# A change to a kernel

A Trainium2 kernel in Tile for eight cores. Each change is traced through the code before it is run; then its result is given, and at the end why.

## The inputs

From the reference program:

~~~python
kernel_name = 'mk_decoder_preln_d1_seqx_r8_bb8fcf'
~~~

The reference program's inputs, by name, type and shape, before any split over the cores:

~~~text
x: bfloat16 [4, 256, 256]
ctx_2048: bfloat16 [4, 256, 256]
L0_attn_Wq: bfloat16 [256, 2048]
L0_attn_Wk: bfloat16 [256, 512]
L0_attn_Wv: bfloat16 [256, 512]
L0_attn_Wo: bfloat16 [2048, 256]
L0_attn_gq: bfloat16 [128]
L0_attn_gk: bfloat16 [128]
L0_xattn_Wq: bfloat16 [256, 256]
L0_xattn_bq: bfloat16 [256]
L0_xattn_Wkv: bfloat16 [256, 512]
L0_xattn_bkv: bfloat16 [512]
L0_xattn_Wp: bfloat16 [256, 256]
L0_xattn_bp: bfloat16 [256]
L0_ffn_w1: bfloat16 [682, 256]
L0_ffn_w3: bfloat16 [682, 256]
L0_ffn_w2: bfloat16 [256, 682]
~~~

## The kernel

This version passes the check below. Lines that stand in the diff are not repeated here, as marked.

~~~python
import math
from concourse import bass, mybir
F32 = mybir.dt.float32
BF = mybir.dt.bfloat16
F16 = mybir.dt.float16
ALU = mybir.AluOpType
# ... lines 7 to 12 stand in the diff
        "ctx_2048": (("core_a", "core_b"), "hbm", None),
    }
def kernel(tc, ins, outs):
    nc = tc.nc
    V, S, G, T, SY = nc.vector, nc.scalar, nc.gpsimd, nc.tensor, nc.sync
    groups = [list(range(8))]
    pid = nc.partition_id()
    own = (pid % 2) * 128
# ... lines 21 to 92 stand in the diff
            V.bn_stats(out=st[:], in_=xin)
            V.bn_aggr(out=mv[:], in_=st[:])
# ... lines 95 to 214 stand in the diff
                S.activation(out=pr[:, hh, :], in_=pS[:, 256 * hh:256 * hh + 256], func=ACTF.Exp,
                             scale=qrs[:, h:h + 1], bias=nb[:, h:h + 1], accum_out=sums[:, h:h + 1])
            V.reciprocal(out=rsum[:, sl], in_=sums[:, sl])
            for hh in range(4):
# ... lines 219 to 251 stand in the diff
        V.tensor_tensor(out=osc[:], in0=hsw[:], in1=sw[:, 1:2], op=ALU.mult)
# ... lines 253 to 409 stand in the diff
        with tc.collective(replica_groups=groups, shared_outs=[every[:]], sems=1) as cc:
            (recv,) = cc.sems
            cc.remote_dma_broadcast_einops(every[:], y[:], remote_sem=recv, repeat="R p f -> S p R f")
            cc.wait_inc(recv, 16, acquire=[every[:]])
        SY.dma_start(out=outs[0][:, :, :].rearrange("b (t p) d -> p (b t) d", p=128), in_=every[:])
~~~

## The check

Each version is built for the chip and then run in the instruction-level simulator with its race detector on. The run must end, and the outputs must be finite and agree with the reference within bounds. A version can fail by a data race, a semaphore race, a deadlock, NaN or inf, wrong values, a read of memory that it has not written, or a refusal by the build. The simulator fills memory that was never written with NaN and refuses most reads of bytes that still belong to an earlier tile. Tile gives a tile its slot at its first write; tiles of one tag take their slots in the order in which the code first writes them, while other ready work may be reordered; a deadlock over slots is found when the kernel is built.

## Change 1, to the kernel above

~~~diff
--- before.py
+++ after.py
@@ -7,6 +7,7 @@
 ACTF = mybir.ActivationFunctionType
 AX = mybir.AxisListType
 MAGIC = 12582912.0
+NW = 682 * 256
 def input_shard_spec():
     return {
         "x": (("core_a", "core_b"), None, None),
@@ -21,72 +22,92 @@
     with (
         tc.sbuf_pool(name="cst", bufs=1) as cst,
         tc.sbuf_pool(name="wk", bufs=2) as wk,
-        tc.psum_pool(name="ps1", bufs=2) as ps1,
-        tc.psum_pool(name="ps2", bufs=3) as ps2,
+        tc.psum_pool(name="psa", bufs=2) as psa,
+        tc.psum_pool(name="psb", bufs=3) as psb,
+        tc.psum_pool(name="psc", bufs=1) as psc,
     ):
-        def P1(dt=F32):
-            n = 512 if dt == F32 else 1024
-            return ps1.tile([128, n], dt, name="p1", tag="p1")
-        def P2():
-            return ps2.tile([128, 1024], F32, name="p2", tag="p2")
+        def PA():
+            return psa.tile([128, 1024], F32, name="pa", tag="pa")
+        def PB(dt=F32):
+            return psb.tile([128, 512 if dt == F32 else 1024], dt, name="pb", tag="pb")
+        def PC():
+            return psc.tile([128, 512], F32, name="pc", tag="pc")
+        S.preload_act_table_set("natural_log_exp_and_others")
+        ones = cst.tile([128, 128], BF, name="ones")
+        V.memset(ones[:], 1.0)
+        ident = cst.tile([128, 128], BF, name="ident")
+        G.affine_select(out=ident[:], in_=ones[:], pattern=[[-1, 128]], compare_op=ALU.is_equal,
+                        fill=0.0, base=0, channel_multiplier=1)
         def load(eng, name, shape, src, dt=BF):
             t = cst.tile(shape, dt, name=name)
             eng.dma_start(out=t[:], in_=src)
             return t
         x_sb = load(SY, "x_sb", [128, 2, 256], ins["x"][0].rearrange("(t p) d -> p t d", p=128))
         ctx_sb = load(S, "ctx_sb", [128, 256], ins["ctx_2048"][0])
+        wk_sb = load(SY, "wk_sb", [128, 2, 512], ins["L0_attn_Wk"].rearrange("(k p) n -> p k n", p=128))
         wkv_x = load(S, "wkv_x", [128, 2, 512], ins["L0_xattn_Wkv"].rearrange("(k p) n -> p k n", p=128))
-        wk_sb = load(SY, "wk_sb", [128, 2, 512], ins["L0_attn_Wk"].rearrange("(k p) n -> p k n", p=128))
-        wv_sb = load(SY, "wv_sb", [128, 2, 512], ins["L0_attn_Wv"].rearrange("(k p) n -> p k n", p=128))
-        wq_sb = load(SY, "wq_sb", [128, 2, 2048], ins["L0_attn_Wq"].rearrange("(k p) n -> p k n", p=128))
-        brow = cst.tile([128, 1024], BF, name="brow")
-        G.memset(brow[:], 0.0)
-        G.dma_start(out=brow[0:1, 0:512], in_=ins["L0_xattn_bkv"][None, :])
-        G.dma_start(out=brow[0:1, 512:768], in_=ins["L0_xattn_bq"][None, :])
-        G.dma_start(out=brow[0:1, 768:1024], in_=ins["L0_xattn_bp"][None, :])
+        wq_d = ins["L0_attn_Wq"].rearrange("(k p) n -> p k n", p=128)
+        wq_g = []
+        for g in range(4):
+            wq_g.append(load(SY, f"wq{g}", [128, 2, 512], wq_d[:, :, 512 * g:512 * g + 512]))
+        brow = cst.tile([1, 1024], BF, name="brow")
+        S.dma_start(out=brow[0:1, 0:512], in_=ins["L0_xattn_bkv"][None, :])
         gq = load(S, "gq", [128, 1], ins["L0_attn_gq"][:, None])
         gk = load(S, "gk", [128, 1], ins["L0_attn_gk"][:, None])
+        wv_sb = load(S, "wv_sb", [128, 2, 512], ins["L0_attn_Wv"].rearrange("(k p) n -> p k n", p=128))
+        wsh = cst.tile([64, 3, 341], BF, name="wsh")
+        names = ("L0_ffn_w1", "L0_ffn_w3", "L0_ffn_w2")
+        for i, nm in enumerate(names):
+            SY.dma_start(out=wsh[:, i, :],
+                         in_=ins[nm][:, :].flatten().rearrange("(p f) -> p f", f=341)[bass.ds(pid * 64, 64), :])
         x_own = load(SY, "x_own", [128, 256], ins["x"][0, bass.ds(own, 128), :])
         wo_sb = load(SY, "wo_sb", [128, 16, 256], ins["L0_attn_Wo"].rearrange("(h p) n -> p h n", p=128))
+        SY.dma_start(out=brow[0:1, 512:768], in_=ins["L0_xattn_bq"][None, :])
+        SY.dma_start(out=brow[0:1, 768:1024], in_=ins["L0_xattn_bp"][None, :])
         xwq = load(SY, "xwq", [128, 2, 256], ins["L0_xattn_Wq"].rearrange("(k p) n -> p k n", p=128))
-        xwp = load(SY, "xwp", [128, 2, 256], ins["L0_xattn_Wp"].rearrange("(k p) n -> p k n", p=128))
         wraw = cst.tile([128, 3, 1536], BF, name="wraw")
-        G.memset(wraw[:], 0.0)
-        for i, nm in enumerate(("L0_ffn_w1", "L0_ffn_w3")):
+        w2v = wraw[:, 2, :].rearrange("p (k n) -> p k n", k=2)
+        V.memset(wraw[:, 0:2, 1280:1536], 0.0)
+        V.memset(w2v[:, :, 682:768], 0.0)
+        for i, nm in enumerate(names[:2]):
             SY.dma_start(out=wraw[:, i, 0:1280].rearrange("p (b d) -> p b d", b=5),
                          in_=ins[nm][0:640].rearrange("(b p) d -> p b d", p=128))
             SY.dma_start(out=wraw[0:42, i, 1280:1536], in_=ins[nm][640:682])
-        w2v = wraw[:, 2, :].rearrange("p (k n) -> p k n", k=2)
         SY.dma_start(out=w2v[:, :, 0:682], in_=ins["L0_ffn_w2"].rearrange("(k p) n -> p k n", p=128))
-        ones = cst.tile([128, 128], BF, name="ones")
-        V.memset(ones[:], 1.0)
-        ones_f = cst.tile([128, 128], F32, name="ones_f")
-        V.memset(ones_f[:], 1.0)
-        ones_h = cst.tile([128, 1], F16, name="ones_h")
-        V.memset(ones_h[:], 1.0)
-        neg_h = cst.tile([128, 128], F16, name="neg_h")
-        V.memset(neg_h[:], -1024.0)
-        ident = cst.tile([128, 128], BF, name="ident")
-        G.affine_select(out=ident[:], in_=ones[:], pattern=[[-1, 128]], compare_op=ALU.is_equal,
-                        fill=0.0, base=0, channel_multiplier=1)
+        xwp = load(SY, "xwp", [128, 2, 256], ins["L0_xattn_Wp"].rearrange("(k p) n -> p k n", p=128))
         maskf = cst.tile([128, 384], BF, name="maskf")
         G.memset(maskf[:], 0.0)
         G.affine_select(out=maskf[:], in_=maskf[:], pattern=[[-1, 384]], compare_op=ALU.is_ge,
                         fill=-1.0e30, base=128, channel_multiplier=1)
-        bdm = cst.tile([128, 4, 128], BF, name="bdm")
-        V.memset(bdm[:], 0.0)
-        for j in range(4):
-            V.memset(bdm[32 * j:32 * j + 32, j, :], 1.0)
-        gqk = cst.tile([128, 1], F32, name="gqk")
-        V.tensor_tensor(out=gqk[:], in0=gq[:], in1=gk[:], op=ALU.mult)
-        epss = cst.tile([128, 3], F32, name="epss")
+        kpad = cst.tile([128, 16, 32], BF, name="kpad")
+        G.memset(kpad[:].rearrange("p a b -> p (a b)").bitcast(F32), 0.0)
+        G.memset(kpad[:, :, 16:19], 1.0)
+        mine = cst.tile([128, 778], BF, name="mine")
+        mstat = mine[:, 768:778].bitcast(F32)
+        V.memset(mstat, 0.0)
+        ident_h = cst.tile([128, 128], F16, name="ident_h")
+        G.tensor_copy(out=ident_h[:], in_=ident[:])
+        qbt = cst.tile([128, 4, 640], BF, name="qbt")
+        G.memset(qbt[:].rearrange("p a b -> p (a b)").bitcast(F32), 0.0)
+        qslot = qbt[:].rearrange("p g (j c) -> p g j c", c=160)
+        quarter = cst.tile([1, 128], BF, name="quarter")
+        V.memset(quarter[:], 0.25)
+        ones_f = cst.tile([128, 128], F32, name="ones_f")
+        G.memset(ones_f[:], 1.0)
+        ones_h = cst.tile([128, 1], F16, name="ones_h")
+        V.memset(ones_h[:], 1.0)
+        neg_h = cst.tile([128, 128], F16, name="neg_h")
+        G.memset(neg_h[:], -1024.0)
+        gqks = cst.tile([128, 1], F32, name="gqks")
+        V.scalar_tensor_tensor(out=gqks[:], in0=gq[:], scalar=math.sqrt(128.0), in1=gk[:],
+                               op0=ALU.mult, op1=ALU.mult)
+        epss = cst.tile([128, 2], F32, name="epss")
         V.memset(epss[:, 0:1], 1e-5)
         V.memset(epss[:, 1:2], 128e-6)
-        V.memset(epss[:, 2:3], math.log(255.0))
-        def rsqrt(out, in_, which, scale=1.0):
-            S.activation(out=out, in_=in_, func=ACTF.Ln, bias=epss[:, which:which + 1], scale=scale)
+        def rsqrt(out, in_, which):
+            S.activation(out=out, in_=in_, func=ACTF.Ln, bias=epss[:, which:which + 1])
             S.activation(out=out, in_=out, func=ACTF.Exp, scale=-0.5)
-        def layernorm(xin, out_bf, sfx):
+        def layernorm(xin, out_bf):
             st = wk.tile([128, 6], F32, name="lnst")
             mv = wk.tile([128, 2], F32, name="lnmv")
             rs = wk.tile([128, 1], F32, name="lnrs")
@@ -95,120 +116,112 @@
             rsqrt(rs[:], mv[:, 1:2], 0)
             V.tensor_scalar(out=out_bf, in0=xin, scalar1=mv[:, 0:1], scalar2=rs[:],
                             op0=ALU.subtract, op1=ALU.mult)
-        pt = P1(BF)
-        for k in range(2):
-            T.transpose(pt[:, 128 * k:128 * k + 128], ctx_sb[:, 128 * k:128 * k + 128], ident[:])
-        ctxT = cst.tile([128, 2, 128], BF, name="ctxT")
-        V.tensor_copy(out=ctxT[:].rearrange("p a b -> p (a b)"), in_=pt[:, 0:256])
-        pkv = P1()
-        for k in range(2):
-            T.matmul(pkv[:], ctxT[:, k, :], wkv_x[:, k, :], start=(k == 0), stop=False)
-        T.matmul(pkv[:], ones[:], brow[:, 0:512], start=False, stop=True)
-        def quant16(src, dst, pre):
+        xnT = cst.tile([128, 2, 256], BF, name="xnT")
+        for t in range(2):
+            xn = wk.tile([128, 256], BF, name="xn")
+            layernorm(x_sb[:, t, :], xn[:])
+            pt = PB(BF)
+            for k in range(2):
+                T.transpose(pt[:, 128 * k:128 * k + 128], xn[:, 128 * k:128 * k + 128], ident[:])
+            V.tensor_copy(out=xnT[:, :, 128 * t:128 * t + 128],
+                          in_=pt[:, 0:256].rearrange("p (a b) -> p a b", a=2))
+        pk = PA()
+        kT = cst.tile([128, 4, 256], BF, name="kT")
+        for hf in range(2):
+            o = slice(512 * hf, 512 * hf + 512)
+            for g in (2 * hf, 2 * hf + 1):
+                for k in range(2):
+                    T.matmul(pk[:, 256 * g:256 * g + 256], wk_sb[:, k, 128 * g:128 * g + 128], xnT[:, k, :],
+                             start=(k == 0), stop=(k == 1))
+            ksq = wk.tile([128, 512], BF, name="ksq")
+            S.activation(out=ksq[:], in_=pk[:, o], func=ACTF.Square)
+            ks = PB()
+            T.matmul(ks[:], ones[:], ksq[:], start=True, stop=True)
+            krs = wk.tile([128, 512], F32, name="krs")
+            rsqrt(krs[:], ks[:], 1)
+            V.scalar_tensor_tensor(out=kT[:, 2 * hf:2 * hf + 2, :].rearrange("p a b -> p (a b)"), in0=pk[:, o],
+                                   scalar=gqks[:], in1=krs[:], op0=ALU.mult, op1=ALU.mult)
+        qT = cst.tile([128, 16, 128], BF, name="qT")
+        qsq = cst.tile([128, 16, 128], BF, name="qsq")
+        pss = PC()
+        for g in range(4):
+            pq = PB()
+            for hh in range(4):
+                for k in range(2):
+                    T.matmul(pq[:, 128 * hh:128 * hh + 128], wq_g[g][:, k, 128 * hh:128 * hh + 128],
+                             xnT[:, k, bass.ds(own, 128)], start=(k == 0), stop=(k == 1))
+            S.copy(out=qT[:, 4 * g:4 * g + 4, :].rearrange("p a b -> p (a b)"), in_=pq[:])
+            V.tensor_tensor(out=qsq[:, 4 * g:4 * g + 4, :], in0=qT[:, 4 * g:4 * g + 4, :],
+                            in1=qT[:, 4 * g:4 * g + 4, :], op=ALU.mult)
+            for h in range(4 * g, 4 * g + 4):
+                T.matmul(pss[:, h:h + 1], qsq[:, h, :], ones[:, 0:1], start=True, stop=True)
+        qrs = cst.tile([128, 16], F32, name="qrs")
+        rsqrt(qrs[:], pss[:, 0:16], 1)
+        v_sb = cst.tile([128, 2, 512], BF, name="v_sb")
+        pv = PA()
+        for t in range(2):
+            for k in range(2):
+                T.matmul(pv[:, 512 * t:512 * t + 512], xnT[:, k, 128 * t:128 * t + 128], wv_sb[:, k, :],
+                         start=(k == 0), stop=(k == 1))
+            S.copy(out=v_sb[:, t, :], in_=pv[:, 512 * t:512 * t + 512])
+        def quant16(src, dst):
             am = wk.tile([128, 16], F32, name="q_am")
             sc = wk.tile([128, 16], F32, name="q_sc")
             rc = wk.tile([128, 16], F32, name="q_rc")
             t = wk.tile([128, 16, 16], F32, name="q_t")
             V.tensor_reduce(out=am[:], in_=src, axis=AX.X, op=ALU.max, apply_absolute_value=True)
-            V.tensor_scalar(out=sc[:], in0=am[:], scalar1=pre / 127.0, scalar2=1e-8,
-                            op0=ALU.mult, op1=ALU.max)
+            V.tensor_scalar(out=sc[:], in0=am[:], scalar1=1.0 / 127.0, scalar2=1e-8, op0=ALU.mult, op1=ALU.max)
             V.reciprocal(out=rc[:], in_=sc[:])
-            if pre != 1.0:
-                V.tensor_scalar(out=rc[:], in0=rc[:], scalar1=pre, scalar2=None, op0=ALU.mult)
             V.tensor_tensor(out=t[:], in0=src, in1=rc[:].unsqueeze(2).to_broadcast([128, 16, 16]), op=ALU.mult)
             V.tensor_scalar(out=t[:], in0=t[:], scalar1=MAGIC, scalar2=-MAGIC, op0=ALU.add, op1=ALU.add)
-            V.tensor_tensor(out=dst, in0=t[:], in1=sc[:].unsqueeze(2).to_broadcast([128, 16, 16]), op=ALU.mult)
-        kpad = cst.tile([128, 16, 32], BF, name="kpad")
-        G.memset(kpad[:], 0.0)
-        G.memset(kpad[:, :, 16:19], 1.0)
-        quant16(pkv[:, 0:256].rearrange("p (h c) -> p h c", c=16), kpad[:, :, 0:16], 1.0)
+            return t, sc
+        pt = PB(BF)
+        for k in range(2):
+            T.transpose(pt[:, 128 * k:128 * k + 128], ctx_sb[:, 128 * k:128 * k + 128], ident[:])
+        ctxT = cst.tile([128, 2, 128], BF, name="ctxT")
+        V.tensor_copy(out=ctxT[:].rearrange("p a b -> p (a b)"), in_=pt[:, 0:256])
+        pkv = PB()
+        for k in range(2):
+            T.matmul(pkv[:], ctxT[:, k, :], wkv_x[:, k, :], start=(k == 0), stop=False)
+        T.matmul(pkv[:], ones[0:1, :], brow[0:1, 0:512], start=False, stop=True)
         vraw = wk.tile([128, 256], BF, name="vraw")
         S.copy(out=vraw[:], in_=pkv[:, 256:512])
-        mine = cst.tile([128, 768], BF, name="mine")
-        pt = P1(BF)
+        t16, s16 = quant16(pkv[:, 0:256].rearrange("p (h c) -> p h c", c=16), None)
+        V.tensor_tensor(out=kpad[:, :, 0:16], in0=t16[:], in1=s16[:].unsqueeze(2).to_broadcast([128, 16, 16]),
+                        op=ALU.mult)
+        pt = PB(BF)
         kflat = kpad[:].rearrange("p h c -> p (h c)")
+        for k in range(2):
+            T.transpose(pt[:, 512 + 128 * k:640 + 128 * k], vraw[:, 128 * k:128 * k + 128], ident[:])
         for g in range(4):
             T.transpose(pt[:, 128 * g:128 * g + 128], kflat[:, 128 * g:128 * g + 128], ident[:])
-        for k in range(2):
-            T.transpose(pt[:, 512 + 128 * k:640 + 128 * k], vraw[:, 128 * k:128 * k + 128], ident[:])
-        V.tensor_copy(out=mine[:], in_=pt[:, 0:768])
-        allkv = cst.tile([128, 8, 768], BF, name="allkv")
+        V.tensor_copy(out=mine[:, 0:768], in_=pt[:, 0:768])
+        V.tensor_reduce(out=mstat[:, 0:2], in_=mine[:, 512:768].rearrange("p (k t) -> p k t", k=2), axis=AX.X,
+                        op=ALU.max, apply_absolute_value=True)
+        V.tensor_reduce(out=mstat[0:64, 2:5], in_=wsh[:], axis=AX.X, op=ALU.add, apply_absolute_value=True)
+        allkv = cst.tile([128, 8, 778], BF, name="allkv")
         with tc.collective(replica_groups=groups, shared_outs=[allkv[:]], sems=1) as cc:
             (recv,) = cc.sems
             cc.remote_dma_broadcast_einops(allkv[:], mine[:], remote_sem=recv, repeat="R p f -> S p R f")
             cc.wait_inc(recv, 16, acquire=[allkv[:]])
-        xnT = cst.tile([128, 2, 256], BF, name="xnT")
-        for t in range(2):
-            xn = wk.tile([128, 256], BF, name="xn")
-            layernorm(x_sb[:, t, :], xn[:], t)
-            pt = P1(BF)
-            for k in range(2):
-                T.transpose(pt[:, 128 * k:128 * k + 128], xn[:, 128 * k:128 * k + 128], ident[:])
-            V.tensor_copy(out=xnT[:, :, 128 * t:128 * t + 128],
-                          in_=pt[:, 0:256].rearrange("p (a b) -> p a b", a=2))
-        v_sb = cst.tile([128, 2, 512], BF, name="v_sb")
-        pk = P2()
-        for t in range(2):
-            for k in range(2):
-                T.matmul(pk[:, 512 * t:512 * t + 512], xnT[:, k, 128 * t:128 * t + 128], wk_sb[:, k, :],
-                         start=(k == 0), stop=(k == 1))
-        pv = P2()
-        for t in range(2):
-            for k in range(2):
-                T.matmul(pv[:, 512 * t:512 * t + 512], xnT[:, k, 128 * t:128 * t + 128], wv_sb[:, k, :],
-                         start=(k == 0), stop=(k == 1))
-        ksq = cst.tile([128, 1024], F32, name="ksq")
-        S.activation(out=ksq[:], in_=pk[:], func=ACTF.Square)
-        kss = cst.tile([128, 8], F32, name="kss")
-        V.tensor_reduce(out=kss[:], in_=ksq[:].rearrange("p (a b) -> p a b", b=128), axis=AX.X, op=ALU.add)
-        krs = cst.tile([128, 8], F32, name="krs")
-        rsqrt(krs[:], kss[:], 1)
-        kn = cst.tile([128, 8, 128], BF, name="kn")
-        V.tensor_tensor(out=kn[:], in0=pk[:].rearrange("p (a b) -> p a b", b=128),
-                        in1=krs[:].unsqueeze(2).to_broadcast([128, 8, 128]), op=ALU.mult)
-        S.copy(out=v_sb[:].rearrange("p a b -> p (a b)"), in_=pv[:])
-        gqks = cst.tile([128, 1], F32, name="gqks")
-        V.tensor_scalar(out=gqks[:], in0=gqk[:], scalar1=math.sqrt(128.0), scalar2=None, op0=ALU.mult)
-        pt = P1(BF)
-        for t in range(2):
-            for g in range(4):
-                o = g * 256 + t * 128
-                T.transpose(pt[:, o:o + 128], kn[:, 4 * t + g, :], ident[:])
-        kT = cst.tile([128, 4, 256], BF, name="kT")
-        V.tensor_scalar(out=kT[:].rearrange("p a b -> p (a b)"), in0=pt[:], scalar1=gqks[:], scalar2=None,
-                        op0=ALU.mult)
-        qT = cst.tile([128, 16, 128], BF, name="qT")
-        qsq = cst.tile([128, 16, 128], BF, name="qsq")
-        pss = P1()
-        for g in range(4):
-            pq = P1()
-            for hh in range(4):
-                h = 4 * g + hh
-                for k in range(2):
-                    T.matmul(pq[:, 128 * hh:128 * hh + 128], wq_sb[:, k, 128 * h:128 * h + 128],
-                             xnT[:, k, bass.ds(own, 128)], start=(k == 0), stop=(k == 1))
-            S.copy(out=qT[:, 4 * g:4 * g + 4, :].rearrange("p a b -> p (a b)"), in_=pq[:])
-            V.tensor_tensor(out=qsq[:, 4 * g:4 * g + 4, :], in0=qT[:, 4 * g:4 * g + 4, :],
-                            in1=qT[:, 4 * g:4 * g + 4, :], op=ALU.mult)
-        for h in range(16):
-            T.matmul(pss[:, h:h + 1], qsq[:, h, :], ones[:, 0:1], start=True, stop=True)
-        qrs = cst.tile([128, 16], F32, name="qrs")
-        rsqrt(qrs[:], pss[:, 0:16], 1)
+        stat = allkv[:, :, 768:778].bitcast(F32)
         mx = cst.tile([128, 16], F32, name="mx")
         nb = cst.tile([128, 16], F32, name="nb")
         sums = cst.tile([128, 16], F32, name="sums")
         rsum = cst.tile([128, 16], F32, name="rsum")
         aoT = cst.tile([128, 16, 128], BF, name="aoT")
+        pw = PC()
+        T.matmul(pw[:, 0:256], ident[:], x_own[:], start=True, stop=False, skip_group_check=True)
         for g in range(4):
             sl = slice(4 * g, 4 * g + 4)
-            pS = P2()
+            pS = PA()
             for hh in range(4):
                 o = pS[:, 256 * hh:256 * hh + 256]
                 T.matmul(o, qT[:, 4 * g + hh, :], kT[:, g, :], start=True, stop=False)
                 T.matmul(o, ident[:], maskf[:, bass.ds(128 - own, 256)], start=False, stop=True)
-            V.tensor_reduce(out=mx[:, sl], in_=pS[:].rearrange("p (a b) -> p a b", b=256), axis=AX.X, op=ALU.max)
+            V.tensor_reduce(out=mx[:, sl], in_=pS[:].rearrange("p (a b) -> p a b", b=256), axis=AX.X, op=ALU.max,
+                            negate=True)
             V.tensor_tensor(out=nb[:, sl], in0=mx[:, sl], in1=qrs[:, sl], op=ALU.mult)
-            V.tensor_scalar(out=nb[:, sl], in0=nb[:, sl], scalar1=-1.0, scalar2=None, op0=ALU.mult)
             pr = wk.tile([128, 4, 256], BF, name="pr")
             for hh in range(4):
                 h = 4 * g + hh
@@ -219,33 +232,142 @@
                 h = 4 * g + hh
                 V.tensor_scalar(out=pr[:, hh, :], in0=pr[:, hh, :], scalar1=rsum[:, h:h + 1], scalar2=None,
                                 op0=ALU.mult)
-            ptr = P1(BF)
+            ptr = PB(BF)
             for t in range(2):
                 for hh in range(4):
                     o = t * 512 + hh * 128
                     T.transpose(ptr[:, o:o + 128], pr[:, hh, 128 * t:128 * t + 128], ident[:])
             prT = wk.tile([128, 2, 512], BF, name="prT")
             V.tensor_copy(out=prT[:].rearrange("p a b -> p (a b)"), in_=ptr[:])
-            po = P1()
+            po = PB()
             for t in range(2):
                 T.matmul(po[:], v_sb[:, t, 128 * g:128 * g + 128], prT[:, t, :], start=(t == 0), stop=(t == 1))
             S.copy(out=aoT[:, sl, :].rearrange("p a b -> p (a b)"), in_=po[:])
-        pw = P1()
-        for h in range(16):
-            T.matmul(pw[:, 0:256], aoT[:, h, :], wo_sb[:, h, :], start=(h == 0), stop=(h == 15))
+            for h in range(4 * g, 4 * g + 4):
+                T.matmul(pw[:, 0:256], aoT[:, h, :], wo_sb[:, h, :], start=False, stop=(h == 15),
+                         skip_group_check=True)
         x1 = cst.tile([128, 256], F32, name="x1")
-        V.tensor_tensor(out=x1[:], in0=pw[:, 0:256], in1=x_own[:], op=ALU.add)
-        asum = cst.tile([128, 3], F32, name="asum")
-        for i in range(3):
-            junk = wk.tile([128, 1536], BF, name="junk")
-            S.activation(out=junk[:], in_=wraw[:, i, :], func=ACTF.Abs, accum_out=asum[:, i:i + 1])
-        pa = P1()
-        T.matmul(pa[:, 0:3], ones_f[:], asum[:], start=True, stop=True)
+        S.copy(out=x1[:], in_=pw[:, 0:256])
+        def norm_T(xin, sfx, pre):
+            xn = wk.tile([128, 256], BF, name="xn")
+            layernorm(xin, xn[:])
+            pt = PB(BF)
+            for k in range(2):
+                T.transpose(pt[:, 128 * k:128 * k + 128], xn[:, 128 * k:128 * k + 128], ident[:])
+            o = cst.tile([128, 2, 128], BF, name="nT" + sfx)
+            V.tensor_scalar(out=o[:].rearrange("p a b -> p (a b)"), in0=pt[:, 0:256], scalar1=pre, scalar2=None,
+                            op0=ALU.mult)
+            return o
+        x1T = norm_T(pw[:, 0:256], "c", 0.25)
+        pq = PB()
+        for k in range(2):
+            T.matmul(pq[:, 0:256], x1T[:, k, :], xwq[:, k, :], start=(k == 0), stop=False)
+        T.matmul(pq[:, 0:256], quarter[0:1, :], brow[0:1, 512:768], start=False, stop=True)
+        t16, s16 = quant16(pq[:, 0:256].rearrange("p (h c) -> p h c", c=16), None)
+        V.tensor_tensor(out=qslot[:, :, :, 0:16], in0=t16[:].rearrange("p (g j) c -> p g j c", j=4),
+                        in1=s16[:].rearrange("p (g j) -> p g j", j=4).unsqueeze(3).to_broadcast([128, 4, 4, 16]),
+                        op=ALU.mult)
+        q1 = []
+        for hf in range(2):
+            pt = PB(BF)
+            for b in range(8):
+                g, j = 2 * hf + b // 4, b % 4
+                T.transpose(pt[:, 128 * b:128 * b + 128], qbt[:, g, 128 * j:128 * j + 128], ident[:])
+            t = cst.tile([128, 2, 4, 128], BF, name=f"q1{hf}")
+            tf = t[:].rearrange("p a b c -> p (a b c)")
+            if hf == 0:
+                V.tensor_copy(out=tf, in_=pt[:])
+            else:
+                S.copy(out=tf, in_=pt[:])
+            q1.append(t)
+        kx = allkv[:, :, 0:512].rearrange("p r (g t) -> p g r t", g=4)
+        vmx = cst.tile([128, 2], F32, name="vmx")
+        V.tensor_reduce(out=vmx[:], in_=stat[:, :, 0:2].rearrange("p r k -> p k r"), axis=AX.X, op=ALU.max)
+        vs = cst.tile([128, 2], F32, name="vs")
+        V.tensor_scalar(out=vs[:], in0=vmx[:], scalar1=1.0 / 127.0, scalar2=1e-8, op0=ALU.mult, op1=ALU.max)
+        vr = cst.tile([128, 2], F32, name="vr")
+        V.reciprocal(out=vr[:], in_=vs[:])
+        vT = allkv[:, :, 512:768].rearrange("p r (k t) -> p k r t", k=2)
+        vq = cst.tile([128, 2, 8, 128], F16, name="vq")
+        for k in range(2):
+            G.tensor_scalar(out=vq[:, k], in0=vT[:, k], scalar1=vr[:, k:k + 1], scalar2=1536.0,
+                            op0=ALU.mult, op1=ALU.add)
+        vi = cst.tile([128, 8, 256], F16, name="vi")
+        for hb in range(2):
+            pt = PB(F16)
+            for b in range(4):
+                for k in range(2):
+                    T.transpose(pt[:, 256 * b + 128 * k:256 * b + 128 * k + 128], vq[:, k, 4 * hb + b, :],
+                                ident_h[:])
+            V.tensor_scalar(out=vi[:, 4 * hb:4 * hb + 4, :].rearrange("p a b -> p (a b)"), in0=pt[:],
+                            scalar1=-1536.0, scalar2=None, op0=ALU.add)
+        cm = cst.tile([128, 16], F32, name="cm")
+        co = cst.tile([128, 16, 16], BF, name="co")
+        acc = PC()
+        LN255 = math.log(255.0)
+        for g in range(4):
+            sl = slice(4 * g, 4 * g + 4)
+            for j in range(4):
+                pS = PA()
+                for nb_ in range(2):
+                    T.matmul(pS[:, 512 * nb_:512 * nb_ + 512], q1[g // 2][:, g % 2, j, :],
+                             kx[:, g, 4 * nb_:4 * nb_ + 4, :], start=True, stop=True)
+                V.tensor_reduce(out=cm[:, 4 * g + j:4 * g + j + 1], in_=pS[:], axis=AX.X, op=ALU.max, negate=True)
+            r1 = wk.tile([128, 4], F32, name="r1")
+            V.tensor_scalar(out=qslot[:, g, :, 16], in0=cm[:, sl], scalar1=LN255, scalar2=None, op0=ALU.add)
+            V.scalar_tensor_tensor(out=r1[:], in0=cm[:, sl], scalar=LN255, in1=qslot[:, g, :, 16],
+                                   op0=ALU.add, op1=ALU.subtract)
+            V.tensor_copy(out=qslot[:, g, :, 17], in_=r1[:])
+            V.tensor_tensor(out=qslot[:, g, :, 18], in0=r1[:], in1=qslot[:, g, :, 17], op=ALU.subtract)
+            pt = PB(BF)
+            for j in range(4):
+                T.transpose(pt[:, 128 * j:128 * j + 128], qbt[:, g, 128 * j:128 * j + 128], ident[:])
+            qbd = wk.tile([128, 512], BF, name="qbd")
+            V.tensor_copy(out=qbd[:], in_=pt[:, 0:512])
+            a0 = 128 * g
+            for kb in range(8):
+                pE = PB()
+                T.matmul(pE[:], kx[:, g, kb, :], qbd[:], start=True, stop=True)
+                u = wk.tile([128, 4, 128], F16, name="u", bufs=4)
+                S.activation(out=u[:].rearrange("p b c -> p (b c)"), in_=pE[:], func=ACTF.Exp)
+                n = wk.tile([128, 4, 128], F16, name="n", bufs=4)
+                G.tensor_scalar(out=n[:].rearrange("p b c -> p (b c)"), in0=u[:].rearrange("p b c -> p (b c)"),
+                                scalar1=1.0, scalar2=1024.0, op0=ALU.mult, op1=ALU.add)
+                first, last = kb == 0, kb == 7
+                T.matmul(acc[:, a0:a0 + 64], neg_h[:], vi[:, kb, 64 * g:64 * g + 64], start=first, stop=False,
+                         skip_group_check=True)
+                for j in range(4):
+                    T.matmul(acc[:, a0 + 64 + j:a0 + 65 + j], u[:, j, :], ones_h[:], start=False, stop=last,
+                             skip_group_check=True)
+                for j in range(4):
+                    T.matmul(acc[:, a0 + 16 * j:a0 + 16 * j + 16], n[:, j, :],
+                             vi[:, kb, 64 * g + 16 * j:64 * g + 16 * j + 16], start=False, stop=last,
+                             skip_group_check=True)
+            rs = wk.tile([128, 4], F32, name="crs")
+            V.reciprocal(out=rs[:], in_=acc[:, a0 + 64:a0 + 68])
+            V.tensor_tensor(out=co[:, sl, :], in0=acc[:, a0:a0 + 64].rearrange("p (a b) -> p a b", b=16),
+                            in1=rs[:].unsqueeze(2).to_broadcast([128, 4, 16]), op=ALU.mult)
+        pt = PB(BF)
+        coflat = co[:].rearrange("p a b -> p (a b)")
+        for k in range(2):
+            T.transpose(pt[:, 128 * k:128 * k + 128], coflat[:, 128 * k:128 * k + 128], ident[:])
+        coT = cst.tile([128, 2, 128], BF, name="coT")
+        for k in range(2):
+            V.tensor_scalar(out=coT[:, k, :], in0=pt[:, 128 * k:128 * k + 128], scalar1=vs[:, k:k + 1],
+                            scalar2=None, op0=ALU.mult)
+        pp = PB()
+        for k in range(2):
+            T.matmul(pp[:, 0:256], coT[:, k, :], xwp[:, k, :], start=(k == 0), stop=False)
+        T.matmul(pp[:, 0:256], ones[0:1, :], brow[0:1, 768:1024], start=False, stop=True)
+        x2 = cst.tile([128, 256], F32, name="x2")
+        V.tensor_tensor(out=x2[:], in0=pp[:, 0:256], in1=x1[:], op=ALU.add)
+        pa = PB()
+        T.matmul(pa[:, 0:24], ones_f[:], stat[:, :, 2:5], start=True, stop=True)
         sw = cst.tile([128, 3], F32, name="sw")
-        thr = cst.tile([128, 6], F32, name="thr")
-        V.tensor_scalar(out=sw[:], in0=pa[:, 0:3], scalar1=1.0 / (682 * 256), scalar2=None, op0=ALU.mult)
-        V.tensor_scalar(out=thr[:, 0:3], in0=sw[:], scalar1=0.5, scalar2=None, op0=ALU.mult)
-        V.tensor_scalar(out=thr[:, 3:6], in0=sw[:], scalar1=-0.5, scalar2=None, op0=ALU.mult)
+        V.tensor_reduce(out=sw[:], in_=pa[:, 0:24].rearrange("p (r i) -> p i r", i=3), axis=AX.X, op=ALU.add)
+        V.tensor_scalar(out=sw[:], in0=sw[:], scalar1=1.0 / NW, scalar2=None, op0=ALU.mult)
+        rw = cst.tile([128, 3], F32, name="rw")
+        V.reciprocal(out=rw[:], in_=sw[:])
         hsw = cst.tile([128, 1], F32, name="hsw")
         V.tensor_scalar(out=hsw[:], in0=sw[:, 0:1], scalar1=0.5, scalar2=None, op0=ALU.mult)
         osc = cst.tile([128, 1], F32, name="osc")
@@ -253,157 +375,52 @@
         V.tensor_tensor(out=osc[:], in0=osc[:], in1=sw[:, 2:3], op=ALU.mult)
         wqt = cst.tile([128, 3, 1536], BF, name="wqt")
         for i in range(3):
-            ta = wk.tile([128, 1536], BF, name="ta")
-            tb = wk.tile([128, 1536], BF, name="tb")
-            V.tensor_scalar(out=ta[:], in0=wraw[:, i, :], scalar1=thr[:, i:i + 1], scalar2=None, op0=ALU.is_gt)
-            V.tensor_scalar(out=tb[:], in0=wraw[:, i, :], scalar1=thr[:, 3 + i:4 + i], scalar2=None, op0=ALU.is_lt)
-            V.tensor_tensor(out=wqt[:, i, :], in0=ta[:], in1=tb[:], op=ALU.subtract)
+            for c in range(2):
+                cs = slice(768 * c, 768 * c + 768)
+                G.tensor_scalar(out=wqt[:, i, cs], in0=wraw[:, i, cs], scalar1=rw[:, i:i + 1], scalar2=192.0,
+                                op0=ALU.mult, op1=ALU.add)
+                G.tensor_scalar(out=wqt[:, i, cs], in0=wqt[:, i, cs], scalar1=193.0, scalar2=191.0,
+                                op0=ALU.min, op1=ALU.max)
         w13T = cst.tile([128, 2, 2, 768], BF, name="w13T")
         for i in range(2):
             for k in range(2):
-                pt = P1(BF)
+                pt = PB(BF)
                 for b in range(6):
                     T.transpose(pt[:, 128 * b:128 * b + 128],
                                 wqt[:, i, 256 * b + 128 * k:256 * b + 128 * k + 128], ident[:])
-                S.copy(out=w13T[:, i, k, :], in_=pt[:, 0:768])
+                S.activation(out=w13T[:, i, k, :], in_=pt[:, 0:768], func=ACTF.Copy, bias=-192.0)
         w2T = cst.tile([128, 6, 256], BF, name="w2T")
         w2q = wqt[:, 2, :].rearrange("p (k n) -> p k n", k=2)
         for hb in range(2):
-            pt = P1(BF)
+            pt = PB(BF)
             for b in range(3):
                 for k in range(2):
                     T.transpose(pt[:, 256 * b + 128 * k:256 * b + 128 * k + 128],
                                 w2q[:, k, 128 * (3 * hb + b):128 * (3 * hb + b) + 128], ident[:])
-            S.copy(out=w2T[:, 3 * hb:3 * hb + 3, :].rearrange("p a b -> p (a b)"), in_=pt[:, 0:768])
-        vT = allkv[:, :, 512:768].rearrange("p r (k t) -> p k r t", k=2)
-        vmx = cst.tile([128, 2], F32, name="vmx")
-        for k in range(2):
-            V.tensor_reduce(out=vmx[:, k:k + 1], in_=vT[:, k], axis=AX.XY, op=ALU.max, apply_absolute_value=True)
-        vs = cst.tile([128, 2], F32, name="vs")
-        V.tensor_scalar(out=vs[:], in0=vmx[:], scalar1=1.0 / 127.0, scalar2=1e-8, op0=ALU.mult, op1=ALU.max)
-        vr = cst.tile([128, 2], F32, name="vr")
-        V.reciprocal(out=vr[:], in_=vs[:])
-        vq = cst.tile([128, 2, 1024], BF, name="vq")
-        for k in range(2):
-            vt1 = wk.tile([128, 8, 128], F32, name="vt1")
-            V.tensor_scalar(out=vt1[:], in0=vT[:, k], scalar1=vr[:, k:k + 1], scalar2=MAGIC,
-                            op0=ALU.mult, op1=ALU.add)
-            V.tensor_scalar(out=vq[:, k, :].rearrange("p (a b) -> p a b", b=128), in0=vt1[:], scalar1=-MAGIC,
-                            scalar2=None, op0=ALU.add)
-        vi = cst.tile([128, 8, 256], BF, name="vi")
-        for hb in range(2):
-            pt = P1(BF)
-            for b in range(4):
-                for k in range(2):
-                    kb = 4 * hb + b
-                    T.transpose(pt[:, 256 * b + 128 * k:256 * b + 128 * k + 128],
-                                vq[:, k, 128 * kb:128 * kb + 128], ident[:])
-            V.tensor_copy(out=vi[:, 4 * hb:4 * hb + 4, :].rearrange("p a b -> p (a b)"), in_=pt[:])
-        def norm_T(xin, sfx):
-            xn = wk.tile([128, 256], BF, name="xn")
-            layernorm(xin, xn[:], sfx)
-            pt = P1(BF)
-            for k in range(2):
-                T.transpose(pt[:, 128 * k:128 * k + 128], xn[:, 128 * k:128 * k + 128], ident[:])
-            o = cst.tile([128, 2, 128], BF, name="nT" + sfx)
-            V.tensor_copy(out=o[:].rearrange("p a b -> p (a b)"), in_=pt[:, 0:256])
-            return o
-        x1T = norm_T(x1[:], "c")
-        pq = P1()
-        for k in range(2):
-            T.matmul(pq[:, 0:256], x1T[:, k, :], xwq[:, k, :], start=(k == 0), stop=False)
-        T.matmul(pq[:, 0:256], ones[:], brow[:, 512:768], start=False, stop=True)
-        qpad = cst.tile([128, 16, 32], BF, name="qpad")
-        G.memset(qpad[:], 0.0)
-        quant16(pq[:, 0:256].rearrange("p (h c) -> p h c", c=16), qpad[:, :, 0:16], 0.25)
-        qflat = qpad[:].rearrange("p h c -> p (h c)")
-        cqT = cst.tile([128, 4, 128], BF, name="cqT")
-        pt = P1(BF)
-        for g in range(4):
-            T.transpose(pt[:, 128 * g:128 * g + 128], qflat[:, 128 * g:128 * g + 128], ident[:])
-        V.tensor_copy(out=cqT[:].rearrange("p a b -> p (a b)"), in_=pt[:, 0:512])
-        kx = allkv[:, :, 0:512].rearrange("p r (g t) -> p g r t", g=4)
-        cm = cst.tile([128, 16], F32, name="cm")
-        co = cst.tile([128, 16, 16], BF, name="co")
-        qm = cst.tile([128, 16, 32], BF, name="qm")
-        G.tensor_copy(out=qm[:], in_=qpad[:])
-        qmflat = qm[:].rearrange("p h c -> p (h c)")
-        for g in range(4):
-            sl = slice(4 * g, 4 * g + 4)
-            for j in range(4):
-                pS = P2()
-                for nb_ in range(2):
-                    T.matmul(pS[:, 512 * nb_:512 * nb_ + 512], cqT[32 * j:32 * j + 32, g, :],
-                             kx[32 * j:32 * j + 32, g, 4 * nb_:4 * nb_ + 4, :], start=True, stop=True)
-                V.tensor_reduce(out=cm[:, 4 * g + j:4 * g + j + 1], in_=pS[:], axis=AX.X, op=ALU.max, negate=True)
-            r1 = wk.tile([128, 4], F32, name="r1")
-            V.tensor_copy(out=qm[:, sl, 16], in_=cm[:, sl])
-            V.tensor_tensor(out=r1[:], in0=cm[:, sl], in1=qm[:, sl, 16], op=ALU.subtract)
-            V.tensor_copy(out=qm[:, sl, 17], in_=r1[:])
-            V.tensor_tensor(out=qm[:, sl, 18], in0=r1[:], in1=qm[:, sl, 17], op=ALU.subtract)
-            pt = P1(BF)
-            T.transpose(pt[:, 0:128], qmflat[:, 128 * g:128 * g + 128], ident[:])
-            qbd = wk.tile([128, 4, 128], BF, name="qbd")
-            V.tensor_tensor(out=qbd[:], in0=bdm[:], in1=pt[:, 0:128].unsqueeze(1).to_broadcast([128, 4, 128]),
-                            op=ALU.mult)
-            acc = P1()
-            for b2 in range(4):
-                pE = P2()
-                for b in range(2):
-                    T.matmul(pE[:, 512 * b:512 * b + 512], kx[:, g, 2 * b2 + b, :],
-                             qbd[:].rearrange("p a b -> p (a b)"), start=True, stop=True)
-                u = wk.tile([128, 2, 4, 128], F16, name="u", bufs=3)
-                S.activation(out=u[:].rearrange("p a b c -> p (a b c)"), in_=pE[:], func=ACTF.Exp,
-                             bias=epss[:, 2:3])
-                n = wk.tile([128, 2, 4, 128], F16, name="n", bufs=3)
-                G.tensor_scalar(out=n[:].rearrange("p a b c -> p (a b c)"),
-                                in0=u[:].rearrange("p a b c -> p (a b c)"), scalar1=1.0, scalar2=1024.0,
-                                op0=ALU.mult, op1=ALU.add)
-                for b in range(2):
-                    kb = 2 * b2 + b
-                    first, last = kb == 0, kb == 7
-                    T.matmul(acc[:, 0:64], neg_h[:], vi[:, kb, 64 * g:64 * g + 64], start=first, stop=False,
-                             skip_group_check=True)
-                    for j in range(4):
-                        T.matmul(acc[:, 16 * j:16 * j + 16], n[:, b, j, :],
-                                 vi[:, kb, 64 * g + 16 * j:64 * g + 16 * j + 16], start=False, stop=last,
-                                 skip_group_check=True)
-                        T.matmul(acc[:, 64 + j:65 + j], u[:, b, j, :], ones_h[:], start=False, stop=last,
-                                 skip_group_check=True)
-            rs = wk.tile([128, 4], F32, name="crs")
-            V.reciprocal(out=rs[:], in_=acc[:, 64:68])
-            V.tensor_tensor(out=co[:, sl, :], in0=acc[:, 0:64].rearrange("p (a b) -> p a b", b=16),
-                            in1=rs[:].unsqueeze(2).to_broadcast([128, 4, 16]), op=ALU.mult)
-        pt = P1(BF)
-        coflat = co[:].rearrange("p a b -> p (a b)")
-        for k in range(2):
-            T.transpose(pt[:, 128 * k:128 * k + 128], coflat[:, 128 * k:128 * k + 128], ident[:])
-        coT = cst.tile([128, 2, 128], BF, name="coT")
-        for k in range(2):
-            V.tensor_scalar(out=coT[:, k, :], in0=pt[:, 128 * k:128 * k + 128], scalar1=vs[:, k:k + 1],
-                            scalar2=None, op0=ALU.mult)
-        pp = P1()
-        for k in range(2):
-            T.matmul(pp[:, 0:256], coT[:, k, :], xwp[:, k, :], start=(k == 0), stop=False)
-        T.matmul(pp[:, 0:256], ones[:], brow[:, 768:1024], start=False, stop=True)
-        x2 = cst.tile([128, 256], F32, name="x2")
-        V.tensor_tensor(out=x2[:], in0=pp[:, 0:256], in1=x1[:], op=ALU.add)
-        x2T = norm_T(x2[:], "f")
-        ph1, ph3 = P2(), P2()
-        for i, ph in enumerate((ph1, ph3)):
-            for b in range(6):
-                for k in range(2):
-                    T.matmul(ph[:, 128 * b:128 * b + 128], w13T[:, i, k, 128 * b:128 * b + 128], x2T[:, k, :],
-                             start=(k == 0), stop=(k == 1))
+            S.activation(out=w2T[:, 3 * hb:3 * hb + 3, :].rearrange("p a b -> p (a b)"), in_=pt[:, 0:768],
+                         func=ACTF.Copy, bias=-192.0)
+        x2T = norm_T(x2[:], "f", 1.0)
+        ph1, ph3 = PA(), PA()
         th = cst.tile([128, 768], BF, name="th")
-        uu = cst.tile([128, 768], F32, name="uu")
+        uu = cst.tile([128, 768], BF, name="uu")
+        h3 = cst.tile([128, 768], BF, name="h3")
         gT = cst.tile([128, 6, 128], BF, name="gT")
-        S.activation(out=th[:], in_=ph1[:, 0:768], func=ACTF.Tanh, scale=hsw[:])
-        V.scalar_tensor_tensor(out=uu[:], in0=th[:], scalar=1.0, in1=ph1[:, 0:768], op0=ALU.add, op1=ALU.mult)
-        V.tensor_tensor(out=gT[:].rearrange("p a b -> p (a b)"), in0=uu[:], in1=ph3[:, 0:768], op=ALU.mult)
-        py = P1()
-        for b in range(6):
-            T.matmul(py[:, 0:256], gT[:, b, :], w2T[:, b, :], start=(b == 0), stop=(b == 5))
+        py = PB()
+        for c in range(3):
+            cs = slice(256 * c, 256 * c + 256)
+            for i, ph in enumerate((ph1, ph3)):
+                for b in (2 * c, 2 * c + 1):
+                    for k in range(2):
+                        T.matmul(ph[:, 128 * b:128 * b + 128], w13T[:, i, k, 128 * b:128 * b + 128], x2T[:, k, :],
+                                 start=(k == 0), stop=(k == 1))
+            S.activation(out=th[:, cs], in_=ph1[:, cs], func=ACTF.Tanh, scale=hsw[:])
+            S.copy(out=h3[:, cs], in_=ph3[:, cs])
+            V.scalar_tensor_tensor(out=uu[:, cs], in0=th[:, cs], scalar=1.0, in1=ph1[:, cs],
+                                   op0=ALU.add, op1=ALU.mult)
+            V.tensor_tensor(out=gT[:, 2 * c:2 * c + 2, :].rearrange("p a b -> p (a b)"), in0=uu[:, cs],
+                            in1=h3[:, cs], op=ALU.mult)
+            for b in (2 * c, 2 * c + 1):
+                T.matmul(py[:, 0:256], gT[:, b, :], w2T[:, b, :], start=(b == 0), stop=(b == 5))
         y = cst.tile([128, 256], BF, name="y")
         V.scalar_tensor_tensor(out=y[:], in0=py[:, 0:256], scalar=osc[:], in1=x2[:], op0=ALU.mult, op1=ALU.add)
         every = cst.tile([128, 8, 256], BF, name="every")
~~~

### Trace

1. Hunks in order.
- `NW = 682 * 256` is added.
- Pools become `psa` (2 tiles of [128,1024] F32), `psb` (3 of 2 KiB) and `psc` (1 of 2 KiB).
- Loads are reordered. `wq` is split in four, `brow` becomes [1,1024], and `wsh` [64,3,341] is new. `wraw` is zeroed only in its pads.
- `kpad`, `mine` [128,778] with F32 view `mstat`, `ident_h`, `qbt`/`qslot`, `quarter` and `gqks` are new or moved.
- K is produced already transposed; V and Q move ahead of the collective; `quant16` returns `t, sc`.
- The broadcast carries 778 columns; `stat` views its tail.
- `pw` opens with an identity matmul; `mx` is negated.
- Cross attention uses block-diagonal `qbt`, F16 `vq`/`vi`, and one `acc` for four groups.
- Ternary weights come from BF16 rounding at 192; the FFN runs in three chunks.

2. PSUM space. `psa` takes 2 × 4 KiB = 4 banks, `psb` 3, `psc` 1: exactly 8. SBUF grows by `wsh`, `qbt` and the like while `bdm`, `ksq` (4 KiB), `vt1`, `junk`, `ta` and `tb` go; the printed tiles stay well below the limit.

3. Can slots deadlock? The PC order is `pss`, `pw`, `acc`. `pss` is last read by `rsqrt(qrs[:], pss[:, 0:16], 1)`, before `pw`'s first matmul. `pw` is last read by `S.copy(out=x1[:]...)` and the layernorm in `norm_T`, both before `acc`. For PA, `ph1, ph3` need both slots, and every earlier `pS` ends in a reduce. For PB, `ks`, `pq`, `pt` and `pE` each end in a read that needs no later PB tile. `py` is first written in chunk 0, after the `pt` of `norm_T` has been read; no other PB tile follows. No cycle appears.

4. Are the weight sums right? 8 cores × 64 rows × 341 = 174592, and 682·256 = 174592. `bass.ds(pid * 64, 64)` reaches rows 448 to 511 for pid 7, in bounds. `V.memset(mstat, 0.0)` covers all partitions and the reduce writes `mstat[0:64, 2:5]`, so rows 64–127 enter the `ones_f` matmul as zeros. Output column 3r+i matches `"p (r i) -> p i r", i=3`.

5. Alignment of the F32 view: column 768 starts at byte 1536, a row is 1556 bytes = 389 words, and core blocks in `allkv` step 1556. All are multiples of 4, as the Trainium skill's operand alignment rule demands. Columns 0:768 of `mine` come from `pt[:, 0:768]`, and all five words of `mstat` are set, so the broadcast sends no unwritten byte.

6. Does narrowing `brow` leave a read of missing rows? All uses are now `brow[0:1, ...]` with `ones[0:1, :]` or `quarter[0:1, :]`, K = 1. The three DMAs fill 0:512, 512:768 and 768:1024.
`wraw`: rows 42–127 of columns 1280:1536 are memset, and `w2v` columns 682:768 too. The G ops read only written bytes.

7. K path. In `hf` = 0, g = 0,1 fill columns 0:512 of `pk`, one bank; g = 1's start clears bits of g = 0's finished columns, while the data stays. `ones` against `ksq` gives the sum over d on every partition, and `krs` is rsqrt(sum+128e-6). `gqks` holds √128·gq·gk. The STT has one PSUM input (`pk`), with `krs` in SBUF. BF16 squares cost a small relative error averaged over 128 terms. The result has d on partitions, tokens on the free axis, as `kT[:, g, :]` needs.

8. Self attention: `mx` is −max, `nb` = −max·qrs, the Exp bias unchanged in meaning. `pw` starts with `ident`×`x_own`, then sixteen `start=False` matmuls; no other start touches that bank meanwhile. Its sum is x_own + attention, copied to `x1`. `norm_T` reads PSUM with V while S copies from the same bank. The Trainium skill's PSUM page makes that read pair a collision if simultaneous; both engines access one tile, so Tile orders the pair by bank.

9. Is `qbt` block diagonal? Slot j starts at 160j; block j is 128j to 128j+127. j=0: offset 0; j=1: 160−128 = 32; j=3: 480−384 = 96. Slot 1 (160) lies beyond block 0. So transposed block j has head j at rows 32j..32j+18, aligned with `kpad`'s 32-row heads. Rest is zero by `G.memset`. `q1` is taken while columns 16–18 are zero, so K's ones add nothing to the max; later writes of 16, 17, 18 are ordered after those transposes by access tracking.
For `hf`=1, b=5: g=3, j=1; read as `q1[1][:, 1, 1, :]`, index 5. It matches.

10. Scale by 0.25 now sits in `x1T` and in the bias row, so `pq` is already 0.25·q, and the floor 1e-8 applies to the same quantity as before. The exponent shift is −max + ln 255 split into three BF16 terms with K ones at 16:19; `u` peaks near 255, as with the removed bias.

11. F16 values: `vq` = v/s + 1536 lies in 1409..1663, where F16 steps by 1, so the store rounds to an integer; −1536 restores it exactly. Transposes use `ident_h` into `PB(F16)`, dtype matched. `n` uses 1024..1279, also step 1.

12. `acc` shared by four groups: does g=1's `start=first` destroy g=0? `a0` = 0, 128, 256, 384; the last column used is 384+67 = 451. The start clears bits over the whole bank. At g=0, kb=7 the last adds land; PE completes matmuls in program order, so by g=1, kb=0 only finished data loses its bits. Within g=1 the denominators at `a0+64+j` follow the start, find bits clear and overwrite at kb=0, adding from kb=1 to 7. The `n` matmuls add onto columns set by `neg_h`. V's read of g=0 against the PE's g=1 write is in one tile and one bank, serialized by Tile.

13. Ternary: w·rw+192 in BF16, step 1 between 128 and 256; ties 192.5 and 191.5 go to the even 192, agreeing with the old strict comparisons. Clamps to 191..193 follow in place on G, SBUF only. `func=ACTF.Copy, bias=-192.0` uses an immediate bias, which the Trainium skill's ScalarE page allows; pads become 0.

14. FFN: chunk c=0 covers b=0,1; c=1 b=2,3 (same bank); c=2 b=4,5 (second bank). Starts clear only finished columns. `py` starts at b=0 and stops at b=5 with no other start in its bank. `uu` and `h3` in BF16 add rounding of about 0.4% before a scaled sum, modest beside BF16 `gT`.

15. Builder names: `preload_act_table_set` and `.flatten()` cannot be settled from the printed lines; the Trainium skill does not say. The table set named contains exp and ln; Tanh may need a switch, which costs time only.

16. Weighing: no certain fault emerged. The riskiest new access is the `acc` bank shared by four groups with repeated starts, closed by `a0 = 128 * g` with every group finished at `last` before the next `first`. Small rounding changes and builder calls are the residue. The forecast is that the version should pass.

Verdict before the run: it passes the check (chance of passing: 79 in 100).

### Result

The version produced NaN or inf.

~~~text
concourse.bass_interp.WorkerFailure: Worker process crashed during simulation: 7 (exit code 1)
Worker 7 raised bass_rust.NonfiniteError: mine_175 has 1 nan elements, 0.0010041773778920308%
~~~

## Trying a fix

Worker 7 reports `mine_175` with 1 NaN element, 0.0010041773778880308%: 1 of 128 × 778 = 99584 BF16 elements. The change put F32 statistics in columns 768:778 through `mstat = mine[:, 768:778].bitcast(F32)`, but the broadcast reads `mine[:]` as BF16. The low half of a finite F32 sum is then judged as a number of its own, and 254 of 65536 patterns are BF16 NaNs. The two maxima are BF16 values with zero low halves; 64 × 3 = 192 sums per core remain, about 0.74 expected hits. Step 5 checked only alignment and written bytes. Every sent element must be a finite BF16 value. An F32 tile keeps the statistics, and the same ten columns carry five rounded values and five remainders. The receiver adds both parts in PSUM; the same pun at `stat` goes too.

~~~diff
--- before.py
+++ after.py
@@ -84,6 +84,6 @@
         G.memset(kpad[:, :, 16:19], 1.0)
         mine = cst.tile([128, 778], BF, name="mine")
-        mstat = mine[:, 768:778].bitcast(F32)
-        V.memset(mstat, 0.0)
+        mstat = cst.tile([128, 5], F32, name="mstat")
+        V.memset(mstat[:], 0.0)
         ident_h = cst.tile([128, 128], F16, name="ident_h")
         G.tensor_copy(out=ident_h[:], in_=ident[:])
@@ -93,6 +93,4 @@
         quarter = cst.tile([1, 128], BF, name="quarter")
         V.memset(quarter[:], 0.25)
-        ones_f = cst.tile([128, 128], F32, name="ones_f")
-        G.memset(ones_f[:], 1.0)
         ones_h = cst.tile([128, 1], F16, name="ones_h")
         V.memset(ones_h[:], 1.0)
@@ -200,4 +198,6 @@
                         op=ALU.max, apply_absolute_value=True)
         V.tensor_reduce(out=mstat[0:64, 2:5], in_=wsh[:], axis=AX.X, op=ALU.add, apply_absolute_value=True)
+        V.tensor_copy(out=mine[:, 768:773], in_=mstat[:])
+        V.tensor_tensor(out=mine[:, 773:778], in0=mstat[:], in1=mine[:, 768:773], op=ALU.subtract)
         allkv = cst.tile([128, 8, 778], BF, name="allkv")
         with tc.collective(replica_groups=groups, shared_outs=[allkv[:]], sems=1) as cc:
@@ -205,5 +205,5 @@
             cc.remote_dma_broadcast_einops(allkv[:], mine[:], remote_sem=recv, repeat="R p f -> S p R f")
             cc.wait_inc(recv, 16, acquire=[allkv[:]])
-        stat = allkv[:, :, 768:778].bitcast(F32)
+        stat = allkv[:, :, 768:778]
         mx = cst.tile([128, 16], F32, name="mx")
         nb = cst.tile([128, 16], F32, name="nb")
@@ -363,5 +363,6 @@
         V.tensor_tensor(out=x2[:], in0=pp[:, 0:256], in1=x1[:], op=ALU.add)
         pa = PB()
-        T.matmul(pa[:, 0:24], ones_f[:], stat[:, :, 2:5], start=True, stop=True)
+        T.matmul(pa[:, 0:24], ones[:], stat[:, :, 2:5], start=True, stop=False)
+        T.matmul(pa[:, 0:24], ones[:], stat[:, :, 7:10], start=False, stop=True)
         sw = cst.tile([128, 3], F32, name="sw")
         V.tensor_reduce(out=sw[:], in_=pa[:, 0:24].rearrange("p (r i) -> p i r", i=3), axis=AX.X, op=ALU.add)
~~~

All 778 columns now hold finite BF16 numbers, so no half word can look like NaN. The maxima remain exact; each sum keeps about 16 significant bits, and averaging over 512 rows leaves an error near F32 rounding, too small to move many ternary choices. The message size is unchanged, `ones_f` goes, and PSUM use stays at 8 banks. The remaining risk is a fault after the broadcast, which the first version may not have reached. Chance of passing: 82 in 100.

The patched version passed the check.

The run confirms that sending BF16 values and remainders ends the NaN and that the outputs stay within bounds; the patched version was not run on a chip. The patch only quiets the check: the words it replaces were finite F32 sums that the receiver read back as F32, so it removes no fault that a chip would meet. It adds no order beyond its data dependencies. The percentage in the message is 0.0010041773778920308%, which the try miscopied; it is still 1 of 99584. The 0.74 expected hits suppose that the low halves are evenly spread. It gives up the sums' full F32 word and adds two Vector instructions and a second matmul. The bitcast memsets on `kpad` and `qbt` write only zeros and need no mending.

## Why change 1 failed

The rule is the check's: an output or a tested tile must be finite, and the message shows that `mine` is tested element by element, evidently as BF16. Before the change `mine` was 768 columns wide, all BF16 values written by `V.tensor_copy`, and the weight sums stayed on each core in the F32 tile `asum`, so no F32 word was sent under a BF16 dtype.

On a chip only the checker objects: the failing version's broadcast has BF16 at both ends and its `stat` reads the words back as F32 (not run).

The trace in hindsight. Step 5 went wrong. It took "Alignment of the F32 view" through 1536 and 1556 bytes and closed with "the broadcast sends no unwritten byte". Both points were right, but F32 payload in `mine = cst.tile([128, 778], BF, name="mine")` was assumed to pass as neutral bytes. Splitting one F32 sum into its two 16-bit halves would have shown a lower half whose exponent bits are arbitrary.

Step 3 is false in one detail: the self-attention `pS` does not end in a reduce, since the Exp activation reads it afterwards. That read needs no later PA tile, so its finding of no slot cycle stands.

Step 4 handled the same sums and verified 174592 and the zero rows, both correct, but not their bit patterns.

Step 15 left the two builder calls open; the build accepted them, since the run reached simulation. Step 16 went wrong in its weighing: it put the main risk in the shared `acc` bank and did not list the F32 words in `mine`. The patched version keeps the shared `acc` bank and passes.

To carry over. When a change packs F32 results into a BF16 tile through a bitcast, read each 16-bit half as BF16 and ask whether a finite-value check on the tile can meet all-ones exponent bits, besides checking alignment and initialisation.
